# A change to a kernel

A Trainium2 kernel in Tile. Each change is traced through the code before it is run; then its result is given, and at the end why.

## The inputs

From the reference program:

~~~python
kernel_name = 'mk_decoder_preln_d1_seqx_r8_217c9c'
~~~

The reference program's inputs, by name, type and shape:

~~~text
x: float32 [64, 128, 128]
ctx_1024: float32 [64, 77, 128]
mask_BxSxS2_if1: int32 [64, 128, 77]
L0_attn_Wq: float32 [128, 128]
L0_attn_Wk: float32 [128, 128]
L0_attn_Wv: float32 [128, 128]
L0_attn_Wff: float32 [128, 128]
L0_attn_bff: float32 [128]
L0_xattn_Wq: float32 [128, 128]
L0_xattn_bq: float32 [128]
L0_xattn_Wk: float32 [128, 128]
L0_xattn_bk: float32 [128]
L0_xattn_Wv: float32 [128, 128]
L0_xattn_bv: float32 [128]
L0_xattn_Wo: float32 [128, 128]
L0_xattn_bo: float32 [128]
L0_ffn_Wp: float32 [128, 128]
L0_ffn_sim_matrix: float32 [8, 128]
L0_ffn_temperature: float32 []
L0_ffn_W1: float32 [8, 128, 512]
L0_ffn_b1: float32 [8, 512]
L0_ffn_W2: float32 [8, 512, 128]
L0_ffn_b2: float32 [8, 128]
~~~

## The kernel

This version passes the check below. Parts that the changes do not touch are left out, as marked.

~~~python
from contextlib import ExitStack, nullcontext
import concourse.bass as bass
import concourse.tile as tile
from concourse import mybir
from concourse.masks import make_identity
from concourse._compat import with_exitstack
F32 = mybir.dt.float32
I32 = mybir.dt.int32
BF16 = mybir.dt.bfloat16
AF = mybir.ActivationFunctionType
ALU = mybir.AluOpType
AX = mybir.AxisListType
P = 128
H = 16
DH = 8
HG = 4
NG = H // HG
GB = 4
EPS = 1e-5
# ... lines 20 to 26 stand in the diff
    ctx: ExitStack,
    tc: tile.TileContext,
    x: bass.AP,
    ctxT: bass.AP,
    mask: bass.AP,
    wqT: bass.AP, wkT: bass.AP, wvT: bass.AP, wffT: bass.AP, bff: bass.AP,
    cqT: bass.AP, bq: bass.AP, ckT: bass.AP, bk: bass.AP,
    cvT: bass.AP, bv: bass.AP, coT: bass.AP, bo: bass.AP,
    wp: bass.AP, wpT: bass.AP, sim: bass.AP, temperature: bass.AP,
    w1: bass.AP,
    b1: bass.AP,
    w2: bass.AP,
    b2: bass.AP,
    out: bass.AP,
):
    nc = tc.nc
    B, S, D = x.shape
    S2 = ctxT.shape[2]
    E, _, F = w1.shape
    NFC = F // P
    NGRP = B // GB
    T = GB * S
    const = ctx.enter_context(tc.tile_pool(name="const", bufs=1))
    xs = [const.tile([P, GB, D], F32, tag=f"xs{g}", name=f"xs{g}") for g in range(NGRP)]
    def load_x(g):
        if g < NGRP:
            nc.sync.dma_start(xs[g], x[g * GB : (g + 1) * GB].rearrange("b t d -> t b d"))
    def load(src, shape, name):
        t = const.tile(shape, F32, tag=name, name=name)
        nc.scalar.dma_start(t, src)
        return t
    load_x(0)
    wq_s, wk_s, wv_s = (
        load(w, [P, D], n) for w, n in ((wqT, "wq_s"), (wkT, "wk_s"), (wvT, "wv_s"))
    )
    bff_s = load(bff.partition_broadcast(P), [P, D], "bff_s")
    for g in range(1, 4):
        load_x(g)
    W = {}
    wpg = const.tile([P, D + E], F32, tag="wpg", name="wpg")
    def load_rest():
        for w, n in (
            (wffT, "wff_s"), (cqT, "cq_s"), (ckT, "ck_s"), (cvT, "cv_s"), (coT, "co_s"),
            (wp, "wp_s"),
        ):
            W[n] = load(w, [P, D], n)
        W["bq_s"] = load(bq.rearrange("(p o) -> p o", o=1), [P, 1], "bq_s")
        W["bk_s"] = load(bk.rearrange("(p o) -> p o", o=1), [P, 1], "bk_s")
        W["bv_s"] = load(bv.rearrange("(p o) -> p o", o=1), [P, 1], "bv_s")
        W["bo_s"] = load(bo.partition_broadcast(P), [P, D], "bo_s")
        W["sim_s"] = load(sim, [E, D], "sim_s")
        W["tmp_s"] = load(temperature.partition_broadcast(E), [E, 1], "tmp_s")
        nc.scalar.dma_start(wpg[:, 0:D], wpT)
    def finish_weights():
        nc.vector.tensor_scalar(W["bq_s"], W["bq_s"], float(DH) ** -0.5, None, ALU.mult)
        t = work.tile([P, P], F32, tag="bvb", name="bvb", bufs=1)
        nc.vector.tensor_copy(t, W["bv_s"].to_broadcast([P, P]))
        pb = ps_m.tile([P, D], F32, tag="mm", name="pb")
        nc.tensor.matmul(pb, t, W["co_s"], start=True, stop=True)
        nc.vector.tensor_tensor(W["bo_s"], pb, W["bo_s"], ALU.add)
# ... lines 87 to 104 stand in the diff
    make_identity(nc, ident)
    ioi = const.tile([P, E], I32, tag="ioi", name="ioi")
    nc.gpsimd.iota(ioi, pattern=[[1, E]], base=-E, channel_multiplier=0)
    iom = const.tile([P, E], F32, tag="iom", name="iom")
    nc.gpsimd.tensor_copy(iom, ioi)
    ident_b = const.tile([P, P], BF16, tag="ident_b", name="ident_b")
    nc.vector.tensor_copy(ident_b, ident)
    ones_f = const.tile([P, P], F32, tag="ones_f", name="ones_f")
    nc.gpsimd.memset(ones_f, 1.0)
    tri = const.tile([P, P], F32, tag="tri", name="tri")
    nc.gpsimd.affine_select(
        out=tri, in_=ones_f, compare_op=ALU.is_ge, fill=0.0, base=-1,
        pattern=[[1, P]], channel_multiplier=-1,
    )
    low = const.tile([P, E, E], F32, tag="low", name="low")
    nc.gpsimd.affine_select(
        out=low, in_=ones_f[:, : E * E].rearrange("p (e f) -> p e f", f=E),
        compare_op=ALU.is_ge, fill=0.0, base=0, pattern=[[1, E], [-1, E]], channel_multiplier=0,
    )
    MAXT = B * S // TILE
    tid = const.tile([P, 64], F32, tag="tid", name="tid")
    tii = const.tile([P, 64], I32, tag="tii", name="tii")
    nc.gpsimd.iota(tii, pattern=[[1, 64]], base=0, channel_multiplier=0)
    nc.gpsimd.tensor_copy(tid, tii)
    stat = const.tile([P, B, 2], F32, tag="stat", name="stat")
    rstd = const.tile([P, B], F32, tag="rstd", name="rstd")
    shift = const.tile([P, B], F32, tag="shift", name="shift")
    work = ctx.enter_context(tc.tile_pool(name="work", bufs=2))
    def stats(i):
        g, b = divmod(i, GB)
        st = work.tile([P, nc.vector.BN_STATS_DIM], F32, tag="st", name="st", bufs=4)
        nc.vector.bn_stats(st, xs[g][:, b, :])
        nc.vector.bn_aggr(stat[:, i, :], st)
    def inverse_root(r, v):
        t = work.tile([P, GB], F32, tag="newton", name="newton")[: v.shape[0], : v.shape[1]]
        nc.gpsimd.tensor_tensor(r, v, half_s[: v.shape[0], : v.shape[1]], ALU.pow)
# ... lines 141 to 163 stand in the diff
        )
    def transposed(psum, src, dst):
        tp = psum.tile([P, GB, P], F32, tag="mm", name="tp")
        for b in range(GB):
            nc.tensor.transpose(tp[:, b, :], src[:, b, :], ident)
        nc.scalar.copy(dst, tp.rearrange("p b t -> p (b t)"))
    ps_m = ctx.enter_context(tc.tile_pool(name="ps_m", bufs=2, space=bass.MemoryType.PSUM))
    hp = ctx.enter_context(tc.tile_pool(name="hp", bufs=1))
    big = ctx.enter_context(tc.tile_pool(name="big", bufs=1, space=bass.MemoryType.DRAM))
    prob = const.tile([P, B, 2], F32, tag="prob", name="prob")
    slot = const.tile([P, B, 2], I32, tag="slot", name="slot")
    slot_f = const.tile([P, B, 2], F32, tag="slot_f", name="slot_f")
    back = const.tile([P, B, 2], I32, tag="back", name="back")
    zero = const.tile([P, 1, D], F32, tag="zero", name="zero")
    nc.vector.memset(zero, 0.0)
    zero_s = zero.to_broadcast([P, TILE // P, D])
    class Part:
        def __init__(self, n, first, last):
            self.n, self.first, self.last = n, first, last
# ... lines 183 to 190 left out
            self.base = const.tile([P, E], F32, tag=f"base{n}", name=f"base{n}")
# ... lines 192 to 194 left out
        def spare(self, n):
            at = E * self.step + n * TILE
            nc.sync.dma_start(
                self.x[at : at + TILE, :].rearrange("(h p) d -> p h d", p=P), zero_s
            )
    parts = [Part(0, 0, SPLIT), Part(1, SPLIT, NGRP)]
    def gate_weights():
# ... lines 202 to 208 left out
        nc.gpsimd.tensor_tensor(rn, rn, sn, ALU.mult)
        nc.gpsimd.tensor_scalar(sq, W["sim_s"], rn, None, ALU.mult)
        pt = ps_m.tile([P, E], F32, tag="mm", name="pt")
        nc.tensor.transpose(pt, sq, ident[:E, :E])
        snT = work.tile([P, E], F32, tag="snT", name="snT", bufs=1)
        nc.vector.tensor_copy(snT, pt)
        pg = ps_m.tile([P, E], F32, tag="mm", name="pg")
        nc.tensor.matmul(pg, W["wp_s"], snT, start=True, stop=True)
        nc.vector.tensor_copy(wpg[:, D:], pg)
    def route(g):
        part = parts[g >= SPLIT]
        v = {}
        at = slice(g * GB, (g + 1) * GB)
        full = [P, GB, E]
        def over_e(t):
# ... lines 224 to 231 stand in the diff
        def project(h):
            if h == 0:
                v["ssq"], v["raw"] = tiny("ssq", (P, GB)), tiny("raw")
            pp = ps_m.tile([P, 2, D + E], F32, tag="mm", name="pp")
            for k in range(2):
                b = 2 * h + k
                nc.tensor.matmul(
                    pp[:, k, :], v["xT"][:, b * S : (b + 1) * S], wpg, start=True, stop=True
                )
            nc.vector.tensor_copy(v["raw"][:, 2 * h : 2 * h + 2, :], pp[:, :, D:])
            for k in range(2):
                b = 2 * h + k
                nc.scalar.activation(
                    pp[:, k, 0:D], pp[:, k, 0:D], AF.Square, accum_out=v["ssq"][:, b : b + 1]
                )
            if h == 1:
                nc.gpsimd.tensor_scalar(v["ssq"], v["ssq"], 1e-24, None, ALU.max)
                v["rn"] = tiny("rnorm", (P, GB))
                inverse_root(v["rn"], v["ssq"])
        ioe = iom.unsqueeze(1).to_broadcast(full)
        def largest(n):
            if n == 0:
                v["gate"] = tiny("gate")
                nc.vector.tensor_tensor(v["gate"], v["raw"], over_e(v["rn"]), ALU.mult)
                left = v["gate"]
            else:
                left = tiny("rest")
                nc.vector.scalar_tensor_tensor(
                    left.rearrange("p b e -> p (b e)"),
                    v["h", 0].rearrange("p b e -> p (b e)"), -3.0e38,
                    v["gate"].rearrange("p b e -> p (b e)"), ALU.mult, ALU.add,
                )
            m = v["v", n] = tiny(f"v{n}", (P, GB))
            nc.vector.tensor_reduce(m, left, AX.X, ALU.max)
            h = v["h", n] = tiny(f"h{n}")
            nc.vector.tensor_tensor(h, left, over_e(m), ALU.is_equal)
            nc.vector.tensor_tensor(h, h, ioe, ALU.mult)
            first = tiny(f"first{n}", (P, GB))
            nc.vector.tensor_reduce(first, h, AX.X, ALU.min)
            nc.vector.tensor_tensor(h, over_e(first), ioe, ALU.is_equal)
        def count():
# ... lines 273 to 290 left out
        def place():
            pr = ps_m.tile([P, GB * E], F32, tag="mm", name="pr")
# ... lines 293 to 298 left out
            row = tiny("row")
# ... lines 300 to 307 left out
            nc.vector.tensor_tensor(prob[:, at, 1], v["e"], p0, ALU.mult)
            for k in range(2):
                at_k = tiny(f"at{k}")
                nc.vector.tensor_tensor(at_k, row, v["h", k], ALU.mult)
                f = tiny(f"f{k}", (P, GB))
                nc.vector.tensor_reduce(f, at_k, AX.X, ALU.add)
                nc.vector.tensor_copy(slot_f[:, at, k], f)
                nc.vector.tensor_copy(slot[:, at, k], f)
            sending.extend(
                lambda behind, b=b, k=k: scatter(b, k, behind)
                for b in range(GB) for k in range(2)
            )
        def scatter(b, k, behind):
            i = nc.gpsimd.indirect_dma_start(
                out=part.x,
                out_offset=bass.IndirectOffsetOnAxis(ap=slot[:, g * GB + b, k : k + 1], axis=0),
                in_=v["xn"][:, b, :], in_offset=None,
            )
# ... lines 326 to 411 stand in the diff
    def apart(inst, group):
        tc.declare_no_dep(inst, group=group, reason="rows of their own")
        tc.add_to_no_dep_group(group, inst)
    def attention():
        jobs = [(cross, g) for cross in (False, True) for g in range(NGRP)]
        NB = len(jobs) * GB
        with (
            tc.tile_pool(name="heads", bufs=1) as heads,
            tc.tile_pool(name="grp", bufs=2) as grp,
            tc.tile_pool(name="unit", bufs=8) as unit,
            tc.tile_pool(name="rows", bufs=3, space=bass.MemoryType.DRAM) as dram,
            tc.tile_pool(name="ps_s", bufs=3, space=bass.MemoryType.PSUM) as ps_s,
            tc.tile_pool(name="ps_t", bufs=2, space=bass.MemoryType.PSUM) as ps_t,
            tc.tile_pool(name="ps_o", bufs=1, space=bass.MemoryType.PSUM) as ps_o,
        ):
            vms = [
                heads.tile([P, GB * NG, HG, 32], F32, tag=f"vm{n}", name=f"vm{n}")
                for n in range(3)
            ]
            last = heads.tile([P, NG], F32, tag="last", name="last")
            nc.gpsimd.memset(last, 1.0)
            for sign in (1, -1):
                nc.gpsimd.affine_select(
                    out=last, in_=last, compare_op=ALU.is_ge, fill=0.0, base=-31 * sign,
# ... lines 436 to 442 stand in the diff
                    for n in range(3)
# ... lines 444 to 455 stand in the diff
                if n >= len(jobs) or not jobs[n][0]:
                    return
                g = jobs[n][1]
                c = grp.tile([P, GB, S2], F32, tag="ctx", name="ctx")
                nc.sync.dma_start(c, ctxT[:, g * GB : (g + 1) * GB, :])
                m = grp.tile([P, GB, S2], I32, tag="mask", name="mask", bufs=1)
                nc.sync.dma_start(m, mask[g * GB : (g + 1) * GB].rearrange("b t k -> t b k"))
                G[n]["ctx"], G[n]["mask"] = c, m
            def prologue(n):
                cross, g = jobs[n]
                v = G[n]
                K = S2 if cross else S
                wq_, wk_, wv_ = (
# ... lines 469 to 477 stand in the diff
                        nc.gpsimd.tensor_scalar(
                            v["bias"], v["mask"], 0.0, NEG, ALU.is_equal, ALU.mult
                        )
                def trans():
                    v["xnT"] = grp.tile([P, T], F32, tag="xnT", name="xnT", bufs=1)
                    transposed(ps_m, v["xn"], v["xnT"])
                def spread(t, K, heads):
                    d = dram.tile([P, GB * K], F32, tag=f"d{K}", name="d")
# ... lines 486 to 492 stand in the diff
                            src[c],
                        )
                def query():
                    pq = ps_m.tile([P, T], F32, tag="mm", name="pq")
                    nc.tensor.matmul(pq, wq_, v["xnT"], start=True, stop=True)
                    qT = grp.tile([P, T], F32, tag="qT", name="qT", bufs=1)
                    if cross:
                        nc.scalar.activation(qT, pq, AF.Identity, bias=W["bq_s"], scale=scale)
                    else:
                        nc.scalar.activation(qT, pq, AF.Copy, scale=scale)
                    v["qh"] = qhs[n % 3]
                    spread(qT, S, v["qh"])
                def key():
                    src = v["ctx"].rearrange("p b k -> p (b k)") if cross else v["xnT"]
                    pk = ps_m.tile([P, GB * K], F32, tag="mm", name="pk")
                    nc.tensor.matmul(pk, wk_, src, start=True, stop=True)
                    kT = grp.tile([P, T], F32, tag="kT", name="kT", bufs=1)[:, : GB * K]
                    if cross:
                        nc.scalar.activation(kT, pk, AF.Identity, bias=W["bk_s"])
                    else:
                        nc.scalar.copy(kT, pk)
                    spread(kT, K, khs[n % 3])
                    v["kh"] = khs[n % 3].rearrange("p r b t -> p r (b t)")[:, :, 0 : GB * K]
                    v["kh"] = v["kh"].rearrange("p r (b t) -> p r b t", t=K)
                def value():
                    pv = ps_m.tile([P, GB, D], F32, tag="mm", name="pv")
                    for b in range(GB):
                        src = v["ctx"][:, b, :] if cross else v["xnT"][:, b * S : (b + 1) * S]
                        nc.tensor.matmul(pv[:K, b, :], src, wv_, start=True, stop=True)
                    v["v"] = vms[n % 3]
# ... lines 523 to 529 stand in the diff
                    if a is not None:
                        n, b = divmod(a, GB)
                        v = G[n]
                        K = S2 if jobs[n][0] else S
                        ps = ps_s.tile([P, HG, K], F32, tag="s", name="ps")
                        v["ps", b, x] = ps
                        rows = slice(32 * x, 32 * x + 31)
                        tiles.append((v, b, rows, ps, "qh", "kh"))
                    if t is not None:
                        n, b = divmod(t, GB)
                        v = G[n]
                        K = S2 if jobs[n][0] else S
                        pt = ps_t.tile([P, HG, S], F32, tag="t", name="pt")
                        v["pt", b, y] = pt
                        rows = slice(32 * y, 32 * y + 32)
                        tiles.append((v, b, rows, pt[:K], "kh", "qh"))
                for r in range(HG):
                    for v, b, rows, pt, still, moving in tiles:
# ... lines 548 to 551 left out
                for v, b, rows, pt, still, moving in tiles:
                    if "bias" in v:
                        one = (v["bias"][:, b, :], ident_b)
                        left, right = one if still == "kh" else one[::-1]
                        K = right.shape[-1]
# ... lines 557 to 569 left out
            def turn(n, p):
                v = G[n]
                m = v.pop(("m", p)).rearrange("p c r b -> p (c r b)")
                R = NG * HG * 2
                pm = ps_m.tile([P, P], F32, tag="mm", name="pm")
                nc.tensor.transpose(pm[:R], m, ident)
                mt = unit.tile([P, P], F32, tag="mt", name="mt", bufs=2)
                nc.scalar.copy(mt[:R], pm[:R])
                md = dram.tile([R, P], F32, tag="md", name="md")
                nc.scalar.dma_start(md, mt[:R])
                nc.sync.dma_start(
                    v["qh"][31::32, :, 2 * p : 2 * p + 2, :].rearrange("p r b q -> p r (b q)"),
                    md.rearrange("(c r b) q -> c r (b q)", c=NG, b=2),
                )
            def exps(i, c):
                n, b = divmod(i, GB)
# ... lines 586 to 592 stand in the diff
            def values(i):
                n, b = divmod(i, GB)
                v = G[n]
                K = S2 if jobs[n][0] else S
                if b % 2 == 0:
                    v["o"] = ps_o.tile([P, 2, S // 32, 2, 32], F32, tag="o", name="po")
                for j in range(HG):
                    first = j % 2 == 0
                    for c in range(NG):
                        w = v["v"][:K, b * NG + c].rearrange("p j w -> p (j w)")
                        at = 32 * j if first else 32 * j - 16
                        nc.tensor.matmul(
                            v["o"][32 * c : 32 * c + 32, b % 2, :, j // 2, :],
                            w[:, at : at + 32],
                            v["e", b, c][:K, j, :].rearrange("p (n q) -> p n q", q=32),
                            start=first, stop=not first,
                        )
                if b % 2:
                    n8 = 2 * S // 32
                    t1 = grp.tile([P, n8, HG, 16], F32, tag="t1", name="t1")
                    nc.vector.transpose(
                        t1.rearrange("p n j w -> p (n j w)"),
                        v["o"].rearrange("p b n r w -> p (b n r w)"),
                    )
                    t2 = grp.tile([P, n8, HG, DH], F32, tag="t2", name="t2")
                    def divide():
                        r = grp.tile([P, n8, HG], F32, tag="r", name="r")
                        nc.vector.reciprocal(r, t1[:, :, :, DH])
                        nc.vector.tensor_tensor(
                            t2, t1[:, :, :, 0:DH],
                            r.unsqueeze(3).to_broadcast([P, n8, HG, DH]), ALU.mult,
                        )
                    def back():
                        v["aT", b // 2] = grp.tile([P, 2, S], F32, tag="aT", name="aT")
                        nc.vector.transpose(
                            v["aT", b // 2].rearrange("p b q -> p (b q)"),
                            t2.rearrange("p n j d -> p (n j d)"),
                        )
                    soon.extend((divide, back))
            def project(n, p):
                cross, g = jobs[n]
                v = G[n]
                wo_ = W["co_s" if cross else "wff_s"]
                py = ps_m.tile([P, 2, D], F32, tag="mm", name="py")
                for k in range(2):
                    nc.tensor.matmul(
                        py[:, k, :], v["aT", p][:, k, :], wo_, start=True, stop=True
# ... lines 640 to 692 stand in the diff
                    near = (2, 3) if half == 0 else (0, 1)
                    score_tiles(a if do_a else None, far, t if do_t else None, near)
                    for x, y in zip(far, near):
                        if do_a:
# ... lines 697 to 721 stand in the diff
        V = [dict() for _ in range(N)]
        def fetch(t):
            v = V[t]
            v["x"] = ff.tile([P, 2, D], F32, tag="x", name="xr", bufs=4)
            v["w"] = ff.tile([P, WE], F32, tag="w", name="wr", bufs=4)
            with behind("SP"):
                row = nc.sync.value_load(
                    part.row[0:1, t : t + 1], min_val=0, max_val=E * part.step + (E - 2) * TILE
                )
            i = nc.sync.dma_start(
                v["x"], part.x[bass.ds(row, TILE), :].rearrange("(h p) d -> p h d", p=P)
            )
            after(i.ins, part.scatters)
            last["SP"] = i.ins
            with behind("DVE"):
                w = nc.vector.value_load(
                    part.wat[0:1, t : t + 1], min_val=0, max_val=(E - 1) * WE
# ... lines 739 to 741 left out
        def turn(t):
            v = V[t]
            tp = ps_m.tile([P, TILE], F32, tag="mm", name="tp")
            for h in range(2):
                nc.tensor.transpose(tp[:, h * P : (h + 1) * P], v["x"][:, h, :], ident)
            v["xT"] = ff.tile([P, TILE], F32, tag="xT", name="xT")
            nc.vector.tensor_copy(v["xT"], tp)
        def hidden(t):
            v = V[t]
            v["h"] = ff.tile([P, NFC, TILE], F32, tag="hT", name="hT")
            for c in range(NFC):
# ... lines 753 to 760 left out
                for n in (c - 1, c):
                    i = nc.scalar.activation(
                        v["h"][:, n, :], ph[:, n % 2, :], AF.Gelu,
                        bias=v["w"][:, WF + n : WF + n + 1],
# ... lines 765 to 799 left out
    def gather(part, ff, g, b):
        i = g * GB + b
        rows = []
# ... lines 803 to 811 left out
    def combine():
        g, b, rows = gathered.pop(0)
        for k, r in enumerate(rows):
            nc.vector.scalar_tensor_tensor(
                xs[g][:, b, :], r, prob[:, g * GB + b, k : k + 1], xs[g][:, b, :],
                ALU.mult, ALU.add,
            )
        if b == GB - 1:
            nc.sync.dma_start(out[g * GB : (g + 1) * GB].rearrange("b t d -> t b d"), xs[g])
    def after(inst, others):
        for o in others:
            tc.add_manual_dep(
                inst, o.name,
                mybir.DependencyInfo(mybir.DependencyClass.Sync, mybir.DependencyReason.DATA),
                reason="rows in DRAM",
            )
    with tc.manual_schedule(
        engines={
            mybir.EngineType.PE, mybir.EngineType.DVE, mybir.EngineType.Activation,
        }
# ... lines 832 to 850 stand in the diff
                    if len(gathered) > 2:
                        combine()
                    if done:
                        gather(parts[0], ff, *done.pop(0))
            experts(parts[1], ff, ps_h, ps_y, some)
            done += [(g, b) for g in range(SPLIT, NGRP) for b in range(GB)]
            while done or gathered:
                if done:
                    g, b = done.pop(0)
                    gather(parts[g >= SPLIT], ff, g, b)
# ... lines 861 to 869 left out
):
# ... lines 871 to 875 left out
    b1 = _np.asarray(L0_ffn_b1)
    ins = {
# ... lines 878 to 917 left out
~~~

## The check

Each version is built for the chip and then run in the instruction-level simulator with its race detector on. The run must end, and the outputs must be finite and agree with the reference within bounds. A version can fail by a data race, a semaphore race, a deadlock, NaN or inf, wrong values, a read of memory that it has not written, or a refusal by the build. The simulator fills memory that was never written with NaN and refuses most reads of bytes that still belong to an earlier tile. Tile gives a tile its slot at its first write; tiles of one tag take their slots in the order in which the code first writes them, while other ready work may be reordered; a deadlock over slots is found when the kernel is built.

## Change 1, to the kernel above

~~~diff
--- before.py
+++ after.py
@@ -20,7 +20,8 @@
 NEG = -(2.0 ** 100)
 LAG = 4
 TILE = 256
-LATER = (2, 3, 4, 5, 7, 8, 9, 10)
+LATER = (6, 7, 8, 10, 11, 12, 13)
+NORM = 2
 SPLIT = 11
 @with_exitstack
 def decoder_layer(
@@ -87,18 +88,17 @@
     WF = 2 * F
     WE = WF + NFC + D
     we_s = const.tile([P, E, WE], F32, tag="we_s", name="we_s")
-    def load_experts():
-        for e in range(E):
-            nc.sync.dma_start(we_s[:, e, 0:F], w1[e])
+    def load_expert(e):
+        nc.sync.dma_start(we_s[:, e, 0:F], w1[e])
+        nc.sync.dma_start(
+            we_s[:, e, F:WF].rearrange("p (c d) -> p c d", d=D),
+            w2[e].rearrange("(c f) d -> f c d", f=P),
+        )
+        if e == 0:
             nc.sync.dma_start(
-                we_s[:, e, F:WF].rearrange("p (c d) -> p c d", d=D),
-                w2[e].rearrange("(c f) d -> f c d", f=P),
-            )
-        nc.sync.dma_start(
-            we_s[:, :, WF : WF + NFC], b1.rearrange("p (e c) -> p e c", e=E)
-        )
-        for e in range(E):
-            nc.sync.dma_start(we_s[:, e, WF + NFC :], b2[e].partition_broadcast(P))
+                we_s[:, :, WF : WF + NFC], b1.rearrange("p (e c) -> p e c", e=E)
+            )
+        nc.sync.dma_start(we_s[:, e, WF + NFC :], b2[e].partition_broadcast(P))
     half_s = const.tile([P, GB], F32, tag="half_s", name="half_s")
     nc.gpsimd.memset(half_s, -0.5)
     ident = const.tile([P, P], F32, tag="ident", name="ident")
@@ -141,23 +141,22 @@
         nc.gpsimd.tensor_tensor(t, r, r, ALU.mult)
         nc.gpsimd.tensor_tensor(t, t, v, ALU.mult)
         nc.gpsimd.tensor_scalar(t, t, -0.5, 1.5, ALU.mult, ALU.add)
-        nc.gpsimd.tensor_tensor(r, r, t, ALU.mult)
+        return nc.gpsimd.tensor_tensor(r, r, t, ALU.mult)
     def root(g):
         at = slice(g * GB, (g + 1) * GB)
         v = work.tile([P, GB], F32, tag="var", name="var")
         nc.gpsimd.tensor_scalar(v, stat[:, at, 1], EPS, None, ALU.add)
         inverse_root(rstd[:, at], v)
         nc.gpsimd.tensor_tensor(shift[:, at], stat[:, at, 0], rstd[:, at], ALU.mult)
-        nc.gpsimd.tensor_scalar(shift[:, at], shift[:, at], -1.0, None, ALU.mult)
-    def normalised(g, tag="xn", bufs=1):
-        xn = work.tile([P, GB, D], F32, tag=tag, name=tag, bufs=bufs)
-        for b in range(GB):
-            i = g * GB + b
-            nc.scalar.activation(
-                xn[:, b, :], xs[g][:, b, :], AF.Identity,
-                bias=shift[:, i : i + 1], scale=rstd[:, i : i + 1],
-            )
-        return xn
+        return nc.gpsimd.tensor_scalar(shift[:, at], shift[:, at], -1.0, None, ALU.mult)
+    def normalised(v, g, b, tag="xn", bufs=2):
+        if b == 0:
+            v["xn"] = work.tile([P, GB, D], F32, tag=tag, name=tag, bufs=bufs)
+        i = g * GB + b
+        nc.scalar.activation(
+            v["xn"][:, b, :], xs[g][:, b, :], AF.Identity,
+            bias=shift[:, i : i + 1], scale=rstd[:, i : i + 1],
+        )
     def add_row(g, row):
         nc.gpsimd.tensor_tensor(
             xs[g], xs[g], row.unsqueeze(1).to_broadcast([P, GB, D]), ALU.add
@@ -224,8 +223,8 @@
             return t.unsqueeze(2).to_broadcast(full)
         def tiny(name, shape=(P, GB, E)):
             return hp.tile(list(shape), F32, tag=name, name=name)
-        def norm():
-            v["xn"] = normalised(g, "x3", 3)
+        def norm(b):
+            normalised(v, g, b, "x3", 3)
         def trans():
             v["xT"] = hp.tile([P, T], F32, tag="x3T", name="x3T")
             transposed(ps_m, v["xn"], v["xT"])
@@ -326,86 +325,96 @@
             apart(i.ins, f"x{part.n}")
             after(i.ins, behind)
             part.scatters.append(i.ins)
-        return [
-            norm, trans, lambda: project(0), lambda: project(1), lambda: largest(0),
+        return [lambda b=b: norm(b) for b in range(GB)], [
+            trans, lambda: project(0), lambda: project(1), lambda: largest(0),
             lambda: largest(1), count, place,
         ]
     def table(part):
-        pn = ps_m.tile([P, E], F32, tag="mm", name="pn")
-        nc.tensor.matmul(pn, ones_f, part.seen, start=True, stop=True)
         M = part.rows // TILE
         N = part.tiles
-        over = hp.tile([P, E, M], F32, tag="over", name="over", bufs=1)
-        need = hp.tile([P, M], F32, tag="need", name="need", bufs=1)
-        nc.vector.tensor_scalar(need, tid[:, :M], float(TILE), None, ALU.mult)
-        count = hp.tile([P, E], F32, tag="count", name="count", bufs=1)
-        nc.vector.tensor_copy(count, pn)
-        nc.vector.tensor_tensor(
-            over, count.unsqueeze(2).to_broadcast([P, E, M]),
-            need.unsqueeze(1).to_broadcast([P, E, M]), ALU.is_gt,
-        )
-        nt = hp.tile([P, E], F32, tag="nt", name="nt", bufs=1)
-        nc.vector.tensor_reduce(nt, over, AX.X, ALU.add)
-        acc = hp.tile([P, E, E], F32, tag="acc", name="acc", bufs=1)
-        nc.vector.tensor_tensor(
-            acc, low, nt.unsqueeze(1).to_broadcast([P, E, E]), ALU.mult
-        )
-        end = hp.tile([P, E], F32, tag="end", name="end", bufs=1)
-        nc.vector.tensor_reduce(end, acc, AX.X, ALU.add)
-        past = hp.tile([1, N, E], F32, tag="past", name="past", bufs=1)
-        nc.vector.tensor_tensor(
-            past, tid[:1, :N].unsqueeze(2).to_broadcast([1, N, E]),
-            end[:1].unsqueeze(1).to_broadcast([1, N, E]), ALU.is_ge,
-        )
-        ex = hp.tile([1, N], F32, tag="ex", name="ex", bufs=1)
-        nc.vector.tensor_reduce(ex, past, AX.X, ALU.add)
-        nc.vector.tensor_tensor(
-            past, past, nt[:1].unsqueeze(1).to_broadcast([1, N, E]), ALU.mult
-        )
-        be = hp.tile([1, N], F32, tag="be", name="be", bufs=1)
-        nc.vector.tensor_reduce(be, past, AX.X, ALU.add)
-        nc.vector.tensor_tensor(be, tid[:1, :N], be, ALU.subtract)
-        nc.vector.tensor_scalar(be, be, float(TILE), None, ALU.mult)
-        rw = hp.tile([1, N], F32, tag="rw", name="rw", bufs=1)
-        nc.vector.tensor_scalar(rw, ex, float(part.step), None, ALU.mult)
-        nc.vector.tensor_tensor(rw, rw, be, ALU.add)
-        part.row = hp.tile([1, N], I32, tag=f"prow{part.n}", name="prow", bufs=1)
-        nc.vector.tensor_copy(part.row, rw)
-        nc.vector.tensor_scalar(ex, ex, float(E - 1), float(WE), ALU.min, ALU.mult)
-        part.wat = hp.tile([1, N], I32, tag=f"pwat{part.n}", name="pwat", bufs=1)
-        nc.vector.tensor_copy(part.wat, ex)
-        nc.vector.tensor_tensor(count, count, part.base, ALU.add)
-        tail = hp.tile([1, E], I32, tag=f"tail{part.n}", name="tail", bufs=1)
-        nc.vector.tensor_copy(tail, count[:1])
-        def tail_zeros(e):
-            with behind("SP"):
-                r = nc.sync.value_load(
-                    tail[0:1, e : e + 1], min_val=e * part.step,
-                    max_val=e * part.step + part.rows,
-                )
-            i = nc.sync.dma_start(
-                part.x[bass.ds(r, TILE), :].rearrange("(h p) d -> p h d", p=P), zero_s
-            )
-            last["SP"] = i.ins
-            apart(i.ins, f"x{part.n}")
-            part.scatters.append(i.ins)
-        clearing.extend(lambda e=e: tail_zeros(e) for e in range(E))
+        v = {}
+        def tiny(name, shape, dtype=F32):
+            v[name] = hp.tile(list(shape), dtype, tag=name, name=name, bufs=1)
+            return v[name]
+        def needs():
+            pn = ps_m.tile([P, E], F32, tag="mm", name="pn")
+            nc.tensor.matmul(pn, ones_f, part.seen, start=True, stop=True)
+            nc.vector.tensor_copy(tiny("count", (P, E)), pn)
+            nc.vector.tensor_scalar(tiny("need", (P, M)), tid[:, :M], float(TILE), None, ALU.mult)
+            nc.vector.tensor_tensor(
+                tiny("over", (P, E, M)), v["count"].unsqueeze(2).to_broadcast([P, E, M]),
+                v["need"].unsqueeze(1).to_broadcast([P, E, M]), ALU.is_gt,
+            )
+        def sums():
+            nc.vector.tensor_reduce(tiny("nt", (P, E)), v["over"], AX.X, ALU.add)
+            nc.vector.tensor_tensor(
+                tiny("acc", (P, E, E)), low, v["nt"].unsqueeze(1).to_broadcast([P, E, E]),
+                ALU.mult,
+            )
+            nc.vector.tensor_reduce(tiny("end", (P, E)), v["acc"], AX.X, ALU.add)
+        def tails():
+            nc.vector.tensor_tensor(v["count"], v["count"], part.base, ALU.add)
+            tail = hp.tile([1, E], I32, tag=f"tail{part.n}", name="tail", bufs=1)
+            nc.vector.tensor_copy(tail, v["count"][:1])
+            def tail_zeros(e):
+                with behind("SP"):
+                    r = nc.sync.value_load(
+                        tail[0:1, e : e + 1], min_val=e * part.step,
+                        max_val=e * part.step + part.rows,
+                    )
+                i = nc.sync.dma_start(
+                    part.x[bass.ds(r, TILE), :].rearrange("(h p) d -> p h d", p=P), zero_s
+                )
+                last["SP"] = i.ins
+                apart(i.ins, f"x{part.n}")
+                part.scatters.append(i.ins)
+            clearing.extend(lambda e=e: tail_zeros(e) for e in range(E))
+        def experts_past():
+            nc.vector.tensor_tensor(
+                tiny("past", (1, N, E)), tid[:1, :N].unsqueeze(2).to_broadcast([1, N, E]),
+                v["end"][:1].unsqueeze(1).to_broadcast([1, N, E]), ALU.is_ge,
+            )
+        def expert():
+            nc.vector.tensor_reduce(tiny("ex", (1, N)), v["past"], AX.X, ALU.add)
+        def tiles_past():
+            nc.vector.tensor_tensor(
+                v["past"], v["past"], v["nt"][:1].unsqueeze(1).to_broadcast([1, N, E]), ALU.mult
+            )
+        def first():
+            nc.vector.tensor_reduce(tiny("be", (1, N)), v["past"], AX.X, ALU.add)
+        def places():
+            ex, be, rw = v["ex"], v["be"], tiny("rw", (1, N))
+            nc.vector.tensor_tensor(be, tid[:1, :N], be, ALU.subtract)
+            nc.vector.tensor_scalar(be, be, float(TILE), None, ALU.mult)
+            nc.vector.tensor_scalar(rw, ex, float(part.step), None, ALU.mult)
+            nc.vector.tensor_tensor(rw, rw, be, ALU.add)
+            part.row = hp.tile([1, N], I32, tag=f"prow{part.n}", name="prow", bufs=1)
+            nc.vector.tensor_copy(part.row, rw)
+            nc.vector.tensor_scalar(ex, ex, float(E - 1), float(WE), ALU.min, ALU.mult)
+            part.wat = hp.tile([1, N], I32, tag=f"pwat{part.n}", name="pwat", bufs=1)
+            nc.vector.tensor_copy(part.wat, ex)
         K = part.last - part.first
         every = slice(part.first * GB, part.last * GB)
-        less = hp.tile([P, E], F32, tag="less", name="less", bufs=1)
-        nc.vector.tensor_scalar(
-            less, nt, -float(TILE), float(part.step), ALU.mult, ALU.add
-        )
         sf = slot_f[:, every, :].rearrange("p b k -> p (b k)")
-        off = hp.tile([P, 2 * GB * SPLIT], F32, tag="off", name="off")[:, : 2 * GB * K]
-        one = hp.tile([P, 2 * GB * SPLIT], F32, tag="one", name="one")[:, : 2 * GB * K]
-        nc.vector.tensor_copy(off, sf)
-        for e in range(1, E):
+        def less():
             nc.vector.tensor_scalar(
-                one, sf, float(e * part.step), less[:, e - 1 : e], ALU.is_ge, ALU.mult
-            )
-            nc.vector.tensor_tensor(off, off, one, ALU.subtract)
-        nc.vector.tensor_copy(back[:, every, :].rearrange("p b k -> p (b k)"), off)
+                tiny("less", (P, E)), v["nt"], -float(TILE), float(part.step), ALU.mult, ALU.add
+            )
+            v["off"] = hp.tile([P, 2 * GB * SPLIT], F32, tag="off", name="off")[:, : 2 * GB * K]
+            nc.vector.tensor_copy(v["off"], sf)
+        def nearer(e):
+            one = hp.tile([P, 2 * GB * SPLIT], F32, tag="one", name="one")[:, : 2 * GB * K]
+            nc.vector.tensor_scalar(
+                one, sf, float(e * part.step), v["less"][:, e - 1 : e], ALU.is_ge, ALU.mult
+            )
+            nc.vector.tensor_tensor(v["off"], v["off"], one, ALU.subtract)
+            if e == E - 1:
+                nc.vector.tensor_copy(
+                    back[:, every, :].rearrange("p b k -> p (b k)"), v["off"]
+                )
+        return [
+            needs, sums, tails, experts_past, expert, tiles_past, first, places, less,
+        ] + [lambda e=e: nearer(e) for e in range(1, E)]
     last, newest, sending, clearing, gathered = {}, [None], [], [], []
     def behind(engine):
         return tc.issue_after(last[engine]) if engine in last else nullcontext()
@@ -436,7 +445,6 @@
                     pattern=[[-32 * sign, NG]], channel_multiplier=sign,
                 )
             one = heads.tile([P, 1], F32, tag="one", name="one")
-            nc.vector.tensor_reduce(one, last, AX.X, ALU.add)
             qhs, khs = (
                 [
                     heads.tile([P, HG, GB, S], F32, tag=f"{name}{n}", name=f"{name}{n}")
@@ -444,12 +452,13 @@
                 ]
                 for name in ("qh", "kh")
             )
-            def clean(n):
+            def clean(n, behind):
                 nc.vector.tensor_copy(
                     khs[n].rearrange("p r b t -> p (r b t)"), one.to_broadcast([P, HG * GB * S])
                 )
                 nc.vector.memset(qhs[n], 0.0)
-                nc.gpsimd.memset(vms[n], 0.0)
+                with tc.issue_after(behind):
+                    nc.gpsimd.memset(vms[n], 0.0)
                 nc.gpsimd.memset(vms[n][:, :, :, DH : DH + 1], 1.0)
             G = [dict() for _ in jobs]
             def loads(n):
@@ -469,9 +478,12 @@
                     (W["cq_s"], W["ck_s"], W["cv_s"]) if cross else (wq_s, wk_s, wv_s)
                 )
                 scale = float(DH) ** -0.5 if cross else float(D) ** -0.5
-                def norm():
-                    loads(n + 1)
-                    v["xn"] = normalised(g)
+                def norm(b):
+                    if b == 0:
+                        loads(n + 1)
+                    normalised(v, g, b)
+                    if b < GB - 1:
+                        return
                     add_row(g, W["bo_s"] if cross else bff_s)
                     if cross:
                         v["bias"] = grp.tile([P, GB, S2], BF16, tag="bias", name="bias", bufs=3)
@@ -486,7 +498,7 @@
                     nc.scalar.dma_start(d, t)
                     src = d.rearrange("(c r d) x -> c d r x", r=HG, d=DH)
                     for c in range(NG):
-                        nc.sync.dma_start(
+                        spread_[0] = nc.sync.dma_start(
                             heads[32 * c : 32 * c + DH].rearrange("p r b t -> p r (b t)")[
                                 :, :, 0 : GB * K
                             ],
@@ -523,7 +535,7 @@
                     dst = v["v"][:K, :, :, 0:DH]
                     got = pv[:K].rearrange("p b (q j d) -> p (b q) j d", j=HG, d=DH)
                     nc.scalar.copy(dst, got)
-                return [norm, trans, query, key, value]
+                return [lambda b=b: norm(b) for b in range(GB)], [trans, query, key, value]
             def score_tiles(a, far, t, near):
                 tiles = []
                 for x, y in zip(far, near):
@@ -586,7 +598,7 @@
                 v = G[n]
                 K = S2 if jobs[n][0] else S
                 pt = v.pop(("pt", b, c))
-                e = unit.tile([P, HG, P], F32, tag="e", name="e")
+                e = unit.tile([P, HG, P], F32, tag="e", name="e", bufs=6)
                 i = nc.scalar.activation(e[:K], pt[:K], AF.Exp)
                 newest[0] = i.ins
                 v["e", b, c] = e
@@ -640,53 +652,67 @@
                     )
                 at = slice(2 * p, 2 * p + 2)
                 nc.vector.tensor_tensor(xs[g][:, at, :], py, xs[g][:, at, :], ALU.add)
-                for b in (2 * p, 2 * p + 1):
-                    stats(g * GB + b)
-                if p == 1:
+                stats(g * GB + 2 * p)
+                def other():
+                    stats(g * GB + 2 * p + 1)
+                    if p == 0:
+                        return
                     root(g)
                     v.clear()
                     if cross:
-                        late.extend((now[0] + w, f) for w, f in zip(LATER, route(g)))
-                        if g == parts[g >= SPLIT].last - 1:
-                            late.append((0, lambda: table(parts[g >= SPLIT])))
-            late, soon, now = [], [], [0]
-            clean(0)
+                        norms, steps = route(g)
+                        bits.extend((now[0] + NORM + w, f) for w, f in enumerate(norms))
+                        late.extend((now[0] + w, f) for w, f in zip(LATER, steps))
+                        part = parts[g >= SPLIT]
+                        if g == part.last - 1:
+                            late.append((now[0] + LATER[-1] + 1, lambda: pieces.extend(table(part))))
+                soon.append(other)
+            late, soon, now, bits, pieces, spread_ = [], [], [0], [], [], [None]
+            def prepare(n):
+                norms, steps = prologue(n)
+                bits.extend((now[0] + 2 * w, f) for w, f in enumerate(norms))
+                return steps
             for i in range(GB):
                 stats(i)
-            root(0)
-            for f in prologue(0):
+            begun = root(0).ins
+            nc.vector.tensor_reduce(one, last, AX.X, ALU.add)
+            clean(0, begun)
+            norms, steps = prologue(0)
+            for f in norms + steps:
                 f()
-            load_rest()
             for g in (1, 2):
                 for i in range(GB):
                     stats(g * GB + i)
-                root(g)
-            clean(1)
-            todo = prologue(1)
-            def next_():
-                if todo:
-                    todo.pop(0)()
+                begun = root(g).ins
+                if g == 1:
+                    clean(1, begun)
+            load_rest()
+            norms, todo = prologue(1)
+            for f in norms:
+                f()
+            steps = []
             for s in range(NB + LAG + 3):
                 a, t, z = s, s - LAG, s - LAG - 1
-                n, b = divmod(s + 9, GB)
-                if 2 < n < NGRP:
-                    stats(s + 9)
-                    if b == GB - 1:
-                        root(n)
+                n, b = divmod(s + 12, GB)
                 if s % GB == 0:
-                    load_x(s // GB + 4)
+                    load_x(s // GB + 5)
+                    if s // GB + 2 < len(jobs):
+                        steps = prepare(s // GB + 2)
                 if s == 1:
-                    clean(2)
-                if s == 2 * GB:
-                    load_experts()
-                if s in range(3 * GB, 3 * GB + E - 1):
-                    for part in parts:
-                        part.spare(s - 3 * GB)
+                    clean(2, begun)
+                if s in range(3 * GB, 3 * GB + 2 * E, 2):
+                    with tc.issue_after(spread_[0].ins):
+                        load_expert((s - 3 * GB) // 2)
+                if s in range(8 * GB, 8 * GB + E - 1):
+                    with tc.issue_after(spread_[0].ins):
+                        for part in parts:
+                            part.spare(s - 8 * GB)
                 if s == 6 * GB:
                     todo.append(finish_weights)
                     todo.append(gate_weights)
-                if s % GB == 2 and s // GB + 2 < len(jobs):
-                    todo += prologue(s // GB + 2)
+                if s % GB == 3:
+                    todo += steps
+                    steps = []
                 do_a, do_t = a < NB, t in range(NB)
                 for half in range(2):
                     far = (0, 1) if half == 0 else (2, 3)
@@ -697,25 +723,46 @@
                             maxima(a, x)
                         if do_t:
                             exps(t, y)
+                    now[0] += 1
                     if soon:
                         soon.pop(0)()
-                    next_()
-                    now[0] += 1
+                    if half == s % 2 and n < NGRP:
+                        stats(s + 12)
+                        if b == GB - 1:
+                            root(n)
+                    if half == 0:
+                        if bits and bits[0][0] <= now[0]:
+                            bits.pop(0)[1]()
+                        if a % 2 == 0 and a in range(2, NB + 1):
+                            turn((a - 1) // GB, (a - 1) % GB // 2)
+                        if z in range(NB):
+                            values(z)
+                    else:
+                        for _ in range(2 if s % 2 or len(todo) > 4 else 1):
+                            if todo:
+                                todo.pop(0)()
+                        if bits and bits[0][0] <= now[0]:
+                            bits.pop(0)[1]()
                     if late and late[0][0] <= now[0]:
                         late.pop(0)[1]()
-                    if half == 0 and z in range(NB):
-                        values(z)
+                    elif pieces:
+                        pieces.pop(0)()
+                    if len(pieces) > 1 and half == 0:
+                        pieces.pop(0)()
                     if sending:
                         sending.pop(0)([newest[0]])
                     if clearing:
                         clearing.pop(0)()
-                if len(todo) > 4:
-                    next_()
-                if a < NB and a % 2:
-                    todo.insert(0, lambda n=a // GB, p=a % GB // 2: turn(n, p))
                 if z in range(NB) and z % 2:
-                    todo.insert(1, lambda n=z // GB, p=z % GB // 2: project(n, p))
-            return soon + todo + [f for _, f in late]
+                    todo.insert(0, lambda n=z // GB, p=z % GB // 2: project(n, p))
+            def rest():
+                for queue in (soon, todo, bits, late, pieces):
+                    if queue:
+                        f = queue.pop(0)
+                        (f[1] if queue is bits or queue is late else f)()
+                        return True
+                return False
+            return rest
     def experts(part, ff, ps_h, ps_y, between):
         flat = we_s.rearrange("p e w -> p (e w)")
         N = part.tiles
@@ -832,19 +879,22 @@
     ):
         rest = attention()
         with (
-            tc.tile_pool(name="ff", bufs=3) as ff,
-            tc.tile_pool(name="ps_h", bufs=4, space=bass.MemoryType.PSUM) as ps_h,
-            tc.tile_pool(name="ps_y", bufs=2, space=bass.MemoryType.PSUM) as ps_y,
+            tc.tile_pool(name="ff", bufs=3, reuse_waits="tile") as ff,
+            tc.tile_pool(
+                name="ps_h", bufs=4, space=bass.MemoryType.PSUM, reuse_waits="tile"
+            ) as ps_h,
+            tc.tile_pool(
+                name="ps_y", bufs=2, space=bass.MemoryType.PSUM, reuse_waits="tile"
+            ) as ps_y,
         ):
             def more(t):
-                if rest and t % 2 == 1:
-                    rest.pop(0)()
+                rest()
                 if sending:
                     sending.pop(0)([newest[0]])
                 if clearing:
                     clearing.pop(0)()
             experts(parts[0], ff, ps_h, ps_y, more)
-            assert not rest and not sending and not clearing
+            assert not rest() and not sending and not clearing
             done = [(g, b) for g in range(SPLIT) for b in range(GB)]
             def some(t):
                 for _ in range(3):
~~~

### Trace

1. The diff, hunk by hunk.
- Constants: `LATER` becomes seven numbers, `NORM = 2` is new.
- `load_expert(e)` replaces `load_experts()`: same slices of `we_s`, one expert per call.
- `inverse_root` and `root` return their last instruction. `normalised` does one batch per call into `v["xn"]`; tag `xn` gets 2 slots.
- `route` returns four norms and seven steps.
- `table` is cut into pieces.
- The reduce into `one` moves; `clean(n, behind)` gains an ordering edge.
- The prologue is split into norms and steps; `spread_[0]` keeps a DMA.
- `e` goes from 8 slots to 6.
- `project` leaves the second `stats` to `other`.
- The main loop is reordered: stats at `s + 12`, `load_x(s // GB + 5)`, queues `bits` and `pieces`, direct `turn` and `values`.
- Three pools take `reuse_waits="tile"`; `rest` becomes a function.

2. `load_expert`. For e = 0 the F, WF and b1 slices are written, then b2 of expert 0. The b1 write covers every expert. Calls run at s = 12, 14, ..., `range(3 * GB, 3 * GB + 2 * E, 2)`, giving e = 0..E-1. All of `we_s` gets written. The edge uses `spread_[0].ins`: prologue(0) has run `spread` before the loop, so it is not None.

3. `LATER` against the steps of `route`: `trans`, two `project`, two `largest`, `count`, `place` are seven, and `LATER` has seven numbers. `zip` drops none.

4. Can `trans` of a routed group run before its four norms? `now` is incremented once per half. At s = 4m the second `project` of a group (z odd, p = 1) enters `todo`. It pops at s = 4m+1, half 1, and `other` pops at s = 4m+2, half 0, with now = 8m+5. Norms are due at 8m+7..8m+10, `trans` at 8m+11. `bits` pops one per half. Prologue norms appended at s = 4m are due at 8m, 8m+2, 8m+4, 8m+6; even when delayed behind the previous route they leave at 8m+3..8m+6. The four route norms then leave at 8m+7..8m+10. `trans` comes after the last of them.

5. Prologue steps: `steps` joins `todo` at s = 4m+3, so its `trans` runs at now = 8m+8, after norm(3) at 8m+6. With `project` in front, the pops are project+trans at 4m+3, query at 4m+4, project+key at 4m+5, value at 4m+6. Job m+2 first scores at s = 4m+8, so its heads are issued in time. `qhs[(m+2) % 3]` was used by job m-1, whose last t is met at s = 4m+3; query at 4m+4 comes later in program order.

6. Do six slots of `e` suffice? At step s, half 0 makes two tiles for t = s-4 while the four of z = s-5 are live: six. `values(z)` then reads those four, and half 1 makes two more. Six is exactly enough, since `values` stands in half 0 before the next two writes.

7. `one` and `last`: the reduce now stands before `clean(0, begun)` and after the memset and selects of `last`. The first reader of `one` is in `clean`. The order is closed by that placement. `root` returns the `tensor_scalar` result, so `.ins` has an object. `clean(2, begun)` at s = 1 holds the one of `root(2)`.

8. `load_rest()` now runs after prologue(0). Job 0 is a self job and uses `wq_s, wk_s, wv_s` and `bff_s`, loaded earlier. `wff_s` is first read in `project`, inside the loop. `finish_weights` is appended at s = 24. All readers come after the loads.

9. `turn`: `a % 2 == 0 and a in range(2, NB + 1)` gives a = 2 → (0, 0), a = 4 → (0, 1), the last a = NB → last job, p = 1. Maxima of units a-2 and a-1 are issued by step a-1. Unit 0 is first needed as t at s = 4, two steps after its turn. The pair is complete.

10. `stats`: the preamble covers group 0, then `for g in (1, 2)`, so batches 0..11. The loop covers s + 12 from 12 on, one half per s. No batch is skipped, and `root(n)` follows at b = 3. At s = 0..3 group 3 is read, at s = 4..7 group 4.

11. Who loads each group? `load_x` holds the only printed DMA into `xs[g]`. The preamble has `load_x(0)` and `for g in range(1, 4): load_x(g)`, so groups 0, 1, 2, 3. Those lines lie between the first and second hunks. The second hunk starts at old line 87, new line 88, and the one-line shift comes from the first hunk alone, so they are unchanged.

12. Old loop: `load_x(s // GB + 4)` at s = 0, 4, 8 loads groups 4, 5, 6. New loop: `load_x(s // GB + 5)` at s = 0, 4, 8 loads groups 5, 6, 7. Group 4 falls between 3 and 5. Could `load_x` drop it for range? Its test is `g < NGRP`, and `SPLIT = 11` with `Part(1, SPLIT, NGRP)` puts NGRP above 11, so group 4 is real. Another writer? `add_row(4, ...)` and the update in `project` both read `xs[4]` as well, and come after: `prepare(4)` is at s = 8. The left-out regions lie outside the hunks, and the old version loaded group 4 at s = 0 of this loop, so no other load was needed there.

13. The first reader is `stats(16)` at s = 4: `nc.vector.bn_stats(st, xs[g][:, b, :])` with g = 4, b = 0. `xs4` has its own tag in `const` and no write before this. Its bytes are not written before this read, so the read is of unwritten memory whatever the schedule. No dependency on a load can exist, as there is no load.

14. Remaining places. `table` pieces keep the order that their data needs: `needs` writes `count`, `need` and `over`; `sums` writes `nt` and `end`; `tails` alters `count` only after `over` was formed. `less` precedes every `nearer`. Meaning of `reuse_waits="tile"`: left open; nothing rests on it here. `rest()` pops one queue entry per call in place of every second t; whether it empties before the `assert` depends on left-out tile counts.

15. Weighing: the queues, the six slots and the moved loads hold up. The missing `load_x(4)` is certain and is met on any schedule once `bn_stats` of batch 16 runs. NaN would be another face of the same fault, but the read of never-written memory comes first. The forecast is a failure by that read.

Verdict before the run: it reads memory that it has not written, or goes out of bounds (chance of passing: 4 in 100).

### Result

The version read memory that it had not written, or went out of bounds.

~~~text
RuntimeError: Attempt to read data for sbuf tensor xs4_62 (id: 10) accessed memory that's uninitialized
~~~

## Trying a fix

Steps 12 and 13 of the trace found this: `xs4_62` in the message is the tile `xs4`, which `stats(16)` reads unwritten. The preamble must supply group 4; putting it there keeps the loop's `load_x(s // GB + 5)` and its longer lead.

~~~diff
--- before.py
+++ after.py
@@ -62,5 +62,5 @@
     )
     bff_s = load(bff.partition_broadcast(P), [P, D], "bff_s")
-    for g in range(1, 4):
+    for g in range(1, 5):
         load_x(g)
     W = {}
~~~

The preamble now loads groups 0 to 4 and the loop loads 5 onward, each once and before its `stats`. `xs4` already has its own tag in `const`, so no space is added, and the build had already accepted the slots and the assert. The remaining risk is a fault later in the run that this early stop hid, in the requeued steps or the pools with `reuse_waits="tile"`. A pass is likely. Chance of passing: 84 in 100.

The patched version passed the check.

The pass confirms that the missing load of group 4 was the only fault this check meets; the patched version was not run on a chip. The patch cures it: `xs4` now gets its input. It gives up no part of the change, though the load now stands before the first prologue's transfers on the sync queue. A single `load_x(4)` just before the loop would by the code close the gap too; that was not run.

## Why change 1 failed

The rule is the check's own: the simulator refuses most reads of memory never written, the `bn_stats` read of `xs4` among them. Before the change, the loop's `s // GB + 4` took up at its first trip just where the preamble's `range(1, 4)` ended.

A chip would be harmed too, by the code though not run: with no load, the skipped group would be computed from whatever bytes lay in SBUF, and `out` for that group would be wrong.

The trace in hindsight. The trace's forecast was right, and steps 11 to 13 decided it.

Step 5 is false as a general schedule: "query at 4m+4, project+key at 4m+5, value at 4m+6". For m = 0 no `project` is in front yet, so trans and query pop at s = 3, key at 4 and value at 5. At s = 24 `finish_weights` and `gate_weights` join `todo`, so for m = 5 query and key both pop at 24 and value at 25. From m = 6 on the backlog puts trans at 4m+4, query at 4m+5, key at 4m+6 and value at 4m+7. That still precedes the first score at 4m+8, so the conclusion stands.

Step 14 left `reuse_waits` and the `assert` on `rest()` open; the patched version keeps both and passes.

To carry over. When a change moves a prefetch loop further ahead, list the indices loaded before the loop and by its first trips, and check that the two ranges join without a gap before the first reader.
